# A change to a kernel

A Trainium2 kernel in Tile for eight cores. Each change is traced through the code before it is run; then its result is given, and at the end why.

## The inputs

From the reference program:

~~~python
kernel_name = 'mk_conv_seq_d2_conv_nchw128_r2_482877'
~~~

The reference program's inputs, by name, type and shape, before any split over the cores:

~~~text
x: bfloat16 [8, 64, 64, 64]
L0_conv_k_td: bfloat16 [9, 64, 64]
L0_conv_k_dt: bfloat16 [9, 64, 64]
L0_conv_k_lr: bfloat16 [9, 64, 64]
L0_conv_k_rl: bfloat16 [9, 64, 64]
L1_conv_gn1_w: bfloat16 [64]
L1_conv_gn1_b: bfloat16 [64]
L1_conv_w_qkv: bfloat16 [384, 64]
L1_conv_w_out: bfloat16 [64, 128]
L1_conv_gn2_w: bfloat16 [64]
L1_conv_gn2_b: bfloat16 [64]
~~~

## The kernel

This version passes the check below.

~~~python
import concourse.bass as bass
import concourse.tile as tile
from concourse import mybir
from concourse.replica_groups import get_cc_xor_peer_info
BF = mybir.dt.bfloat16
F32 = mybir.dt.float32
ALU = mybir.AluOpType
ACTF = mybir.ActivationFunctionType
def input_shard_spec():
    return {"x": (("core_a", "core_b", "hbm"), None, None, None)}
def kernel(tc, ins, outs):
    nc = tc.nc
    out = outs[0]
    x = ins["x"]
    kins = [ins["L0_conv_k_td"], ins["L0_conv_k_dt"], ins["L0_conv_k_lr"], ins["L0_conv_k_rl"]]
    g1w, g1b = ins["L1_conv_gn1_w"], ins["L1_conv_gn1_b"]
    g2w, g2b = ins["L1_conv_gn2_w"], ins["L1_conv_gn2_b"]
    wqkv, wout = ins["L1_conv_w_qkv"], ins["L1_conv_w_out"]
    with (
        tc.sbuf_pool(name="sb", bufs=1) as sb,
        tc.sbuf_pool(name="rot", bufs=3) as rot,
        tc.psum_pool(name="psA", bufs=3) as psA,
        tc.psum_pool(name="psT", bufs=1) as psT,
        tc.psum_pool(name="psO", bufs=1) as psO,
    ):
        W = [sb.tile([128, 5, 128], BF, name=f"W{i}") for i in range(4)]
        XR = sb.tile([128, 4098], BF, name="XR")
        xf = x[0].rearrange("c h w -> c (h w)")
        def load_w(i, eng):
            k = kins[i]
            nc.gpsimd.memset(W[i][:], 0.0)
            for pi in range(2):
                for po in range(2):
                    if pi == po:
                        src, d0, n = k[0:9:2], 0, 5
                    elif pi == 1:
                        src, d0, n = k[1:9:2], 0, 4
                    else:
                        src, d0, n = k[1:9:2], 1, 4
                    eng.dma_start(
                        out=W[i][64 * pi : 64 * pi + 64, d0 : d0 + n, 64 * po : 64 * po + 64],
                        in_=src.rearrange("t i o -> i t o"),
                    )
        nc.sync.dma_start(out=XR[0:64, 1 : 1 + 1024], in_=xf[:, 0:1024])
        nc.scalar.dma_start(out=XR[64:128, 0:1024], in_=xf[:, 0:1024])
        load_w(0, nc.sync)
        nc.sync.dma_start(out=XR[0:64, 1 + 1024 : 1 + 4096], in_=xf[:, 1024:4096])
        nc.scalar.dma_start(out=XR[64:128, 1024:4096], in_=xf[:, 1024:4096])
        for i in range(1, 4):
            load_w(i, nc.sync)
        WIN = sb.tile([128, 5, 128], BF, name="WIN")
        WO = sb.tile([64, 128], BF, name="WO")
        nc.gpsimd.memset(WIN[:], 0.0)
        nc.sync.dma_start(out=WIN[:, 0, 0:64], in_=wqkv[0:128, :])
        nc.sync.dma_start(out=WIN[:, 1, 64:128], in_=wqkv[0:128, :])
        nc.sync.dma_start(out=WIN[:, 2, 0:64], in_=wqkv[128:256, :])
        nc.sync.dma_start(out=WIN[:, 3, 64:128], in_=wqkv[128:256, :])
        nc.sync.dma_start(out=WIN[:, 4, 0:64], in_=wqkv[256:384, :])
        nc.sync.dma_start(out=WIN[:, 4, 64:128], in_=wqkv[256:384, :])
        nc.sync.dma_start(out=WO[:], in_=wout[:, :])
        GNP = sb.tile([128, 4], BF, name="GNP")
        for j, v in enumerate((g1w, g1b, g2w, g2b)):
            for e in range(2):
                nc.sync.dma_start(out=GNP[64 * e : 64 * e + 64, j : j + 1], in_=v.rearrange("(c o) -> c o", o=1))
        GN = sb.tile([128, 4], F32, name="GN")
        nc.gpsimd.tensor_copy(out=GN[:], in_=GNP[:])
        IDN = sb.tile([128, 128], BF, name="IDN")
        nc.gpsimd.memset(IDN[:], 1.0)
        nc.gpsimd.affine_select(out=IDN[:], in_=IDN[:], pattern=[[1, 128]], compare_op=ALU.is_equal,
                                fill=0.0, base=0, channel_multiplier=-1)
        HM = sb.tile([128, 4, 32], F32, name="HM")
        nc.gpsimd.memset(HM[:], 1.0)
        nc.gpsimd.affine_select(out=HM[:], in_=HM[:], pattern=[[-32, 4], [0, 32]], compare_op=ALU.is_ge,
                                fill=0.0, base=0, channel_multiplier=1)
        nc.gpsimd.affine_select(out=HM[:], in_=HM[:], pattern=[[32, 4], [0, 32]], compare_op=ALU.is_ge,
                                fill=0.0, base=31, channel_multiplier=-1)
        CB = sb.tile([128, 2, 32, 2], F32, name="CB")
        nc.gpsimd.memset(CB[:], 0.0)
        for base in (0, 64, -64):
            T = sb.tile([128, 2, 32, 2], F32, name=f"CBT{base+64}")
            nc.gpsimd.memset(T[:], 0.25)
            nc.gpsimd.affine_select(out=T[:], in_=T[:], pattern=[[-64, 2], [-2, 32], [0, 2]],
                                    compare_op=ALU.is_ge, fill=0.0, base=-base, channel_multiplier=1)
            nc.gpsimd.affine_select(out=T[:], in_=T[:], pattern=[[64, 2], [2, 32], [0, 2]],
                                    compare_op=ALU.is_ge, fill=0.0, base=1 + base, channel_multiplier=-1)
            nc.gpsimd.tensor_tensor(out=CB[:], in0=CB[:], in1=T[:], op=ALU.add)
        NH = sb.tile([128, 1], F32, name="NH")
        nc.gpsimd.memset(NH[:], -0.5)
        NEG1 = sb.tile([128, 1], F32, name="NEG1")
        nc.gpsimd.memset(NEG1[:], -1.0)
        C1 = sb.tile([128, 128], BF, name="C1")
        nc.gpsimd.memset(C1[:], 1.0 / 128)
        ON = sb.tile([128, 512], BF, name="ON")
        nc.gpsimd.memset(ON[:], 1.0)
        EPS = sb.tile([128, 64], BF, name="EPS")
        nc.gpsimd.memset(EPS[:], 1e-6)
        SEL2 = sb.tile([128, 32, 4, 32], BF, name="SEL2")
        nc.gpsimd.memset(SEL2[:], 1.0)
        nc.gpsimd.affine_select(out=SEL2[:], in_=SEL2[:], pattern=[[-4, 32], [-1, 4], [0, 32]],
                                compare_op=ALU.is_equal, fill=0.0, base=0, channel_multiplier=1)
        BIG = sb.tile([128, 33 * 128], BF, name="BIG")
        nc.gpsimd.memset(BIG[:], 0.0)
        SEL = sb.tile([128, 128], F32, name="SEL")
        nc.gpsimd.memset(SEL[:], 1.0)
        nc.gpsimd.affine_select(out=SEL[:], in_=SEL[:], pattern=[[0, 128]], compare_op=ALU.is_equal,
                                fill=0.0, base=-64, channel_multiplier=1)
        HM4 = HM[:, :, 0]
        XT = sb.tile([128, 16, 2, 128], BF, name="XT")
        nc.gpsimd.memset(XT[:, :, :, 64:128], 1.0)
        WT = sb.tile([128, 5, 128], BF, name="WT")
        WOT = sb.tile([128, 64], BF, name="WOT")
        for j in range(5):
            pt = psT.tile([128, 512], BF, name="pt")
            nc.tensor.transpose(pt[:, 0:128], WIN[:, j, :], IDN[:])
            nc.scalar.copy(out=WT[:, j, :], in_=pt[:, 0:128])
        pt = psT.tile([128, 512], BF, name="pt")
        nc.tensor.transpose(pt[:, 0:64], WO[:], IDN[0:64, 0:64])
        nc.scalar.copy(out=WOT[:], in_=pt[:, 0:64])
        Y1 = sb.tile([128, 64, 32], BF, name="Y1")
        Y2 = sb.tile([128, 64, 32], BF, name="Y2")
        C3 = sb.tile([128, 64, 32], BF, name="C3")
        Y3 = sb.tile([128, 64, 32], BF, name="Y3")
        Z = sb.tile([128, 64, 32], BF, name="Z")
        R = sb.tile([128, 2048], BF, name="R")
        xv = XR[:, 1:4097].rearrange("p (h w t) -> p h w t", w=32, t=2)
        def conv(Wt, src):
            p = psA.tile([128, 512], F32, name="a")
            for n, d in enumerate((0, -1, 1, -2, 2)):
                lo, hi = max(0, -d), 32 - max(0, d)
                nc.tensor.matmul(p[:, lo:hi], Wt[:, d + 2, :], src[:, lo + d : hi + d],
                                 start=(n == 0), stop=(n == 4))
            return p
        def step(Wt, prev, cur, new):
            p = conv(Wt, prev)
            nc.vector.scalar_tensor_tensor(out=new, in0=p[:, 0:32], scalar=0.0, in1=cur,
                                           op0=ALU.max, op1=ALU.add)
        nc.vector.tensor_copy(out=Y1[:, 0, :], in_=xv[:, 0, :, 0])
        for h in range(1, 64):
            step(W[0], Y1[:, h - 1, :], xv[:, h, :, 0], Y1[:, h, :])
        c3v = C3[:].rearrange("p (w t) h -> p w t h", t=2)
        def to_c3(src, h):
            hp, h2 = h % 2, h // 2
            for wp in range(2):
                eng = nc.scalar if wp == 0 else nc.gpsimd
                o = c3v[64 * hp : 64 * hp + 64, :, wp, h2]
                i = src[64 * wp : 64 * wp + 64, h, :]
                if wp == 0:
                    nc.scalar.copy(out=o, in_=i)
                else:
                    nc.gpsimd.tensor_copy(out=o, in_=i)
        to_c3(Y1, 63)
        prev = Y1[:, 63, :]
        for h in range(62, -1, -1):
            step(W[1], prev, Y1[:, h, :], Y2[:, h, :])
            prev = Y2[:, h, :]
            to_c3(Y2, h)
        prev = C3[:, 0, :]
        nc.scalar.copy(out=Y3[:, 0, :], in_=C3[:, 0, :])
        for w in range(1, 64):
            step(W[2], prev, C3[:, w, :], Y3[:, w, :])
            prev = Y3[:, w, :]
        rv = R[:].rearrange("p (h t w) -> p h t w", t=2, w=64)
        ST = sb.tile([128, 2, 16], F32, name="ST")
        def finish_cols(g):
            w0 = 4 * g
            for hp in range(2):
                for a in range(2):
                    o = rv[64 * a : 64 * a + 64, :, hp, w0 : w0 + 4]
                    i = Z[64 * hp : 64 * hp + 64, w0 : w0 + 4, 16 * a : 16 * a + 16].rearrange("p w h -> p h w")
                    nc.gpsimd.tensor_copy(out=o, in_=i)
            zz = Z[:, w0 : w0 + 4, :]
            j1 = rot.tile([128, 4, 32], BF, name="j1")
            j2 = rot.tile([128, 4, 32], BF, name="j2")
            nc.scalar.activation(out=j1[:], in_=zz, func=ACTF.Identity, accum_out=ST[:, 0, g : g + 1])
            nc.scalar.activation(out=j2[:], in_=zz, func=ACTF.Square, accum_out=ST[:, 1, g : g + 1])
            pt = psT.tile([128, 512], BF, name="pt")
            nc.tensor.transpose(pt[:, 0:128], zz.rearrange("p w h -> p (w h)"), IDN[:])
            nc.scalar.copy(out=XT[:, g, :, 0:64], in_=pt[:, 0:128].rearrange("p (e c) -> p e c", e=2))
        nc.scalar.copy(out=Z[:, 63, :], in_=Y3[:, 63, :])
        prev = Y3[:, 63, :]
        for w in range(62, -1, -1):
            step(W[3], prev, Y3[:, w, :], Z[:, w, :])
            prev = Z[:, w, :]
            if w % 4 == 0:
                finish_cols(w // 4)
        def gn_affine(S, n, wcol, bcol, nm):
            pg = psA.tile([128, 512], F32, name="a")
            nc.tensor.matmul(pg[:, 0:2], CB[:].rearrange("p a g t -> p (a g t)"), S, start=True, stop=True)
            m = sb.tile([128, 2], F32, name=nm + "m")
            nc.vector.tensor_scalar(out=m[:], in0=pg[:, 0:2], scalar1=1.0 / n, scalar2=None, op0=ALU.mult)
            v = sb.tile([128, 4], F32, name=nm + "v")
            nc.vector.tensor_tensor(out=v[:, 0:1], in0=m[:, 0:1], in1=m[:, 0:1], op=ALU.mult)
            nc.vector.tensor_tensor(out=v[:, 0:1], in0=m[:, 1:2], in1=v[:, 0:1], op=ALU.subtract)
            nc.vector.tensor_scalar(out=v[:, 3:4], in0=v[:, 0:1], scalar1=1e-5, scalar2=None, op0=ALU.add)
            nc.gpsimd.tensor_tensor(out=v[:, 1:2], in0=v[:, 3:4], in1=NH[:], op=ALU.pow)
            st = sb.tile([128, 2], F32, name=nm + "st")
            nc.vector.tensor_tensor(out=st[:, 0:1], in0=v[:, 1:2], in1=GN[:, wcol : wcol + 1], op=ALU.mult)
            nc.vector.tensor_tensor(out=v[:, 2:3], in0=m[:, 0:1], in1=st[:, 0:1], op=ALU.mult)
            nc.vector.tensor_tensor(out=st[:, 1:2], in0=GN[:, bcol : bcol + 1], in1=v[:, 2:3], op=ALU.subtract)
            return st
        S1 = sb.tile([128, 2], F32, name="S1")
        nc.vector.reduce_sum(S1[:], ST[:], axis=mybir.AxisListType.X)
        st1 = gn_affine(S1[:], 2048.0, 0, 1, "g1")
        XNZ = sb.tile([128, 2048], BF, name="XNZ")
        XNR = sb.tile([128, 2048], BF, name="XNR")
        zf = Z[:].rearrange("p w h -> p (w h)")
        nc.vector.tensor_scalar(out=XNZ[:], in0=zf, scalar1=st1[:, 0:1], scalar2=st1[:, 1:2], op0=ALU.mult, op1=ALU.add)
        nc.vector.tensor_scalar(out=XNR[:], in0=R[:], scalar1=st1[:, 0:1], scalar2=st1[:, 1:2], op0=ALU.mult, op1=ALU.add)
        s2 = sb.tile([128, 1], F32, name="s2")
        nc.scalar.copy(out=s2[0:64, :], in_=st1[0:64, 0:1])
        nc.scalar.copy(out=s2[64:128, :], in_=st1[64:128, 1:2])
        WV = sb.tile([128, 128], F32, name="WV")
        nc.gpsimd.tensor_scalar(out=WV[:], in0=WT[:, 4, :], scalar1=s2[:, 0:1], scalar2=None, op0=ALU.mult)
        def elu1(p, dst):
            e = rot.tile([128, 512], BF, name="e")
            nc.scalar.activation(out=e[:], in_=p[:], func=ACTF.Exp, bias=NEG1[:, 0:1])
            nc.vector.scalar_tensor_tensor(out=dst, in0=e[:], scalar=1.0, in1=p[:], op0=ALU.min, op1=ALU.max)
        KT = sb.tile([128, 8, 512], BF, name="KT")
        Q = sb.tile([128, 8, 512], BF, name="Q")
        pG = psT.tile([128, 512], F32, name="pt")
        wk = WT[:, 2:4, :].rearrange("p a b -> p (a b)")
        for j in range(8):
            p = psA.tile([128, 512], F32, name="a")
            nc.tensor.matmul(p[:], C1[:], ON[:], start=True, stop=False, skip_group_check=True)
            for u in range(2):
                c = 2 * j + u
                nc.tensor.matmul(p[:, 256 * u : 256 * u + 256], XNZ[:, 128 * c : 128 * c + 128],
                                 wk, start=False, stop=(u == 1), skip_group_check=True)
            elu1(p, KT[:, j, :])
            for u in range(2):
                for e in range(2):
                    nc.tensor.matmul(pG[:, 0:128], XT[:, 2 * j + u, e, :], KT[:, j, 256 * u + 128 * e : 256 * u + 128 * e + 128],
                                     start=(j == 0 and u == 0 and e == 0), stop=(j == 7 and u == 1 and e == 1))
        for j in range(8):
            e, b = j % 2, j // 2
            p = psA.tile([128, 512], F32, name="a")
            nc.tensor.matmul(p[:], C1[:], ON[:], start=True, stop=False)
            nc.tensor.matmul(p[:], WT[:, e, :], XNR[:, 512 * b : 512 * b + 512], start=False, stop=True)
            elu1(p, Q[:, j, :])
        GS = sb.tile([128, 128], F32, name="GS")
        nc.vector.tensor_copy(out=GS[:], in_=pG[:, 0:128])
        hm = HM[:].rearrange("p a b -> p (a b)")
        pk = psA.tile([128, 512], F32, name="a")
        nc.tensor.matmul(pk[:, 0:128], WV[:], GS[:], start=True, stop=True)
        nc.tensor.matmul(pk[:, 128:132], GS[:], SEL[:, 0:4], start=True, stop=True, skip_group_check=True)
        nc.vector.tensor_tensor(out=BIG[:, 0 : 132 * 32].rearrange("p (s q) -> p s q", q=132)[:, :, 0:4],
                                in0=pk[:, 128:132].unsqueeze(1).broadcast_to([128, 32, 4]),
                                in1=HM4.unsqueeze(1).broadcast_to([128, 32, 4]), op=ALU.mult)
        KV = sb.tile([128, 128], BF, name="KV")
        nc.vector.tensor_tensor(out=KV[:], in0=pk[:, 0:128], in1=hm, op=ALU.mult)
        M = sb.tile([128, 2, 128], BF, name="M")
        nc.gpsimd.memset(M[:], 0.0)
        pm = psA.tile([128, 512], F32, name="a")
        nc.tensor.matmul(pm[:, 0:64], KV[:], WOT[:], start=True, stop=True)
        nc.scalar.copy(out=M[:, 0, 0:64], in_=pm[:, 0:64])
        nc.scalar.copy(out=M[:, 1, 64:128], in_=pm[:, 0:64])
        ST2 = sb.tile([128, 2, 4], F32, name="ST2")
        PO = []
        RC = sb.tile([128, 2, 64], BF, name="RC")
        for half in range(2):
            pq = psA.tile([128, 512], F32, name="a")
            nc.tensor.matmul(pq[:, 0:64], C1[:], EPS[:], start=True, stop=False)
            for s in range(32):
                nc.tensor.matmul(pq[:, 0:64], BIG[:, 128 * s : 128 * s + 128],
                                 Q[:, 4 * half + s // 8, 64 * (s % 8) : 64 * (s % 8) + 64],
                                 start=False, stop=(s == 31))
            with nc.allow_low_precision(reason="bf16 operand of a matmul"):
                nc.vector.reciprocal(out=RC[:, half], in_=pq[:, 0:64])
            for b in range(2 * half, 2 * half + 2):
                po = psO.tile([128, 512], F32, name=f"o{b}")
                PO.append(po)
                for e in range(2):
                    j = 2 * b + e
                    p = psA.tile([128, 512], F32, name="a")
                    for u in range(8):
                        nc.tensor.matmul(p[:, 64 * u : 64 * u + 64],
                                         SEL2[:, 8 * (j % 4) + u].rearrange("p h d -> p (h d)"), RC[:, half],
                                         start=(u == 0), stop=True, skip_group_check=True)
                    qn = rot.tile([128, 512], BF, name="qn")
                    nc.vector.tensor_tensor(out=qn[:], in0=Q[:, j, :], in1=p[:], op=ALU.mult)
                    nc.tensor.matmul(po[:], M[:, e, :], qn[:], start=(e == 0), stop=(e == 1))
                j1 = rot.tile([128, 512], BF, name="s1")
                j2 = rot.tile([128, 512], BF, name="s2")
                nc.scalar.activation(out=j1[:], in_=po[:], func=ACTF.Identity, accum_out=ST2[:, 0, b : b + 1])
                nc.scalar.activation(out=j2[:], in_=po[:], func=ACTF.Square, accum_out=ST2[:, 1, b : b + 1])
        S2 = sb.tile([128, 2], F32, name="S2")
        nc.vector.reduce_sum(S2[:], ST2[:], axis=mybir.AxisListType.X)
        st2 = gn_affine(S2[:], 2048.0, 2, 3, "g2")
        F = sb.tile([128, 2048], BF, name="F")
        for b in range(4):
            r = R[:, 512 * b : 512 * b + 512]
            f = F[:, 512 * b : 512 * b + 512]
            t = rot.tile([128, 512], BF, name="ft")
            if b % 2 == 0:
                nc.scalar.activation(out=t[:], in_=PO[b][:], func=ACTF.Identity, bias=st2[:, 1:2], scale=st2[:, 0:1])
                nc.vector.tensor_tensor(out=f, in0=t[:], in1=r, op=ALU.add)
            else:
                nc.vector.scalar_tensor_tensor(out=t[:], in0=PO[b][:], scalar=st2[:, 0:1], in1=r, op0=ALU.mult, op1=ALU.add)
                nc.vector.tensor_scalar(out=f, in0=t[:], scalar1=st2[:, 1:2], scalar2=None, op0=ALU.add)
        ALL = sb.tile([128, 8, 2048], BF, name="ALL")
        ov = out.rearrange("b c (a h) w -> b a c (h w)", a=2)
        ET = mybir.EngineType
        def store(b, src):
            for a, eng in ((0, nc.sync), (1, nc.scalar)):
                eng.dma_start(out=ov[b, a], in_=src[64 * a : 64 * a + 64])
        with tc.collective(replica_groups=[list(range(8))], shared_outs=[ALL[:]], sems=7) as cc:
            for arm in tc.SwitchCoreId([ET.Pool, ET.SP, ET.Activation], n=128):
                r = arm.logical % 8
                base = arm.logical - r
                if r == 0:
                    cc.wait_entry_barrier(synchronizes=[ALL[:]])
                    store(0, F[:])
                    for q in range(1, 8):
                        info = get_cc_xor_peer_info(base + q, q)
                        n = bin(info.peer_dma_mask).count("1")
                        cc.wait_inc(cc.sems[q - 1], n, acquire=[ALL[:, q, :]])
                        store(q, ALL[:, q, :])
                else:
                    info = get_cc_xor_peer_info(arm.logical, r)
                    cc.remote_dma(ALL[:, r, :], F[:], remote_sem=cc.sems[r - 1], pid=info.peer_pid,
                                  routing_id=info.peer_routing_id, dma_engine_mask=info.peer_dma_mask)
~~~

## The check

Each version is built for the chip and then run in the instruction-level simulator with its race detector on. The run must end, and the outputs must be finite and agree with the reference within bounds. A version can fail by a data race, a semaphore race, a deadlock, NaN or inf, wrong values, a read of memory that it has not written, or a refusal by the build. The simulator fills memory that was never written with NaN and refuses most reads of bytes that still belong to an earlier tile. Tile gives a tile its slot at its first write; tiles of one tag take their slots in the order in which the code first writes them, while other ready work may be reordered; a deadlock over slots is found when the kernel is built. The race detector takes semaphore waits and drains, with what follows from them, as order. Queue order serves between TensorE's matmuls and transposes, except in the row-tile case below; on another engine it does not order a compute instruction's write after an earlier compute instruction's read, whatever the distance. It also counts as data races, when nothing orders them, two engines on one PSUM bank and 32-partition quadrant, reads included; two matmuls from different row tiles of one tiling mode into one bank and quadrant; and two Pool instructions in which different Q7 cores both read or both write the same 16 partitions, the cores being counted from each operand's start partition. A wait on an engine's compute instruction covers its earlier compute instructions. Most reads of SBUF or PSUM bytes last written under another tensor's name are refused, padding included.

## Change 1, to the kernel above

~~~diff
--- before.py
+++ after.py
@@ -16,6 +16,7 @@
     g1w, g1b = ins["L1_conv_gn1_w"], ins["L1_conv_gn1_b"]
     g2w, g2b = ins["L1_conv_gn2_w"], ins["L1_conv_gn2_b"]
     wqkv, wout = ins["L1_conv_w_qkv"], ins["L1_conv_w_out"]
+    PE = mybir.EngineType.PE
     with (
         tc.sbuf_pool(name="sb", bufs=1) as sb,
         tc.sbuf_pool(name="rot", bufs=3) as rot,
@@ -26,28 +27,20 @@
         W = [sb.tile([128, 5, 128], BF, name=f"W{i}") for i in range(4)]
         XR = sb.tile([128, 4098], BF, name="XR")
         xf = x[0].rearrange("c h w -> c (h w)")
-        def load_w(i, eng):
-            k = kins[i]
-            nc.gpsimd.memset(W[i][:], 0.0)
-            for pi in range(2):
-                for po in range(2):
-                    if pi == po:
-                        src, d0, n = k[0:9:2], 0, 5
-                    elif pi == 1:
-                        src, d0, n = k[1:9:2], 0, 4
-                    else:
-                        src, d0, n = k[1:9:2], 1, 4
-                    eng.dma_start(
-                        out=W[i][64 * pi : 64 * pi + 64, d0 : d0 + n, 64 * po : 64 * po + 64],
-                        in_=src.rearrange("t i o -> i t o"),
-                    )
-        nc.sync.dma_start(out=XR[0:64, 1 : 1 + 1024], in_=xf[:, 0:1024])
-        nc.scalar.dma_start(out=XR[64:128, 0:1024], in_=xf[:, 0:1024])
-        load_w(0, nc.sync)
-        nc.sync.dma_start(out=XR[0:64, 1 + 1024 : 1 + 4096], in_=xf[:, 1024:4096])
-        nc.scalar.dma_start(out=XR[64:128, 1024:4096], in_=xf[:, 1024:4096])
+        def load_w(i):
+            k = kins[i].rearrange("t i o -> i t o")
+            wv = W[i][:].rearrange("p d (q o) -> p (d q) o", q=2)
+            nc.vector.memset(wv[0:64, 9, :], 0.0)
+            nc.vector.memset(wv[64:128, 0, :], 0.0)
+            nc.sync.dma_start(out=wv[0:64, 0:9, :], in_=k)
+            nc.scalar.dma_start(out=wv[64:128, 1:10, :], in_=k)
+        load_w(0)
+        nc.sync.dma_start(out=XR[0:64, 0:512], in_=xf[:, 0:512])
+        nc.scalar.dma_start(out=XR[64:128, 1 : 1 + 512], in_=xf[:, 0:512])
+        nc.sync.dma_start(out=XR[0:64, 512:4096], in_=xf[:, 512:4096])
+        nc.scalar.dma_start(out=XR[64:128, 1 + 512 : 1 + 4096], in_=xf[:, 512:4096])
         for i in range(1, 4):
-            load_w(i, nc.sync)
+            load_w(i)
         WIN = sb.tile([128, 5, 128], BF, name="WIN")
         WO = sb.tile([64, 128], BF, name="WO")
         nc.gpsimd.memset(WIN[:], 0.0)
@@ -109,13 +102,14 @@
         nc.gpsimd.memset(XT[:, :, :, 64:128], 1.0)
         WT = sb.tile([128, 5, 128], BF, name="WT")
         WOT = sb.tile([128, 64], BF, name="WOT")
-        for j in range(5):
+        def wt_transpose(j):
             pt = psT.tile([128, 512], BF, name="pt")
-            nc.tensor.transpose(pt[:, 0:128], WIN[:, j, :], IDN[:])
-            nc.scalar.copy(out=WT[:, j, :], in_=pt[:, 0:128])
-        pt = psT.tile([128, 512], BF, name="pt")
-        nc.tensor.transpose(pt[:, 0:64], WO[:], IDN[0:64, 0:64])
-        nc.scalar.copy(out=WOT[:], in_=pt[:, 0:64])
+            if j < 5:
+                nc.tensor.transpose(pt[:, 0:128], WIN[:, j, :], IDN[:])
+                nc.scalar.copy(out=WT[:, j, :], in_=pt[:, 0:128])
+            else:
+                nc.tensor.transpose(pt[:, 0:64], WO[:], IDN[0:64, 0:64])
+                nc.scalar.copy(out=WOT[:], in_=pt[:, 0:64])
         Y1 = sb.tile([128, 64, 32], BF, name="Y1")
         Y2 = sb.tile([128, 64, 32], BF, name="Y2")
         C3 = sb.tile([128, 64, 32], BF, name="C3")
@@ -129,60 +123,72 @@
                 lo, hi = max(0, -d), 32 - max(0, d)
                 nc.tensor.matmul(p[:, lo:hi], Wt[:, d + 2, :], src[:, lo + d : hi + d],
                                  start=(n == 0), stop=(n == 4))
+            f = psO.tile([128, 512], F32, name="o3")
+            nc.tensor.matmul(f[:, 0:400], Wt[:, 0, :], XR[:, 2:402], start=True, stop=True)
             return p
         def step(Wt, prev, cur, new):
             p = conv(Wt, prev)
             nc.vector.scalar_tensor_tensor(out=new, in0=p[:, 0:32], scalar=0.0, in1=cur,
                                            op0=ALU.max, op1=ALU.add)
-        nc.vector.tensor_copy(out=Y1[:, 0, :], in_=xv[:, 0, :, 0])
-        for h in range(1, 64):
-            step(W[0], Y1[:, h - 1, :], xv[:, h, :, 0], Y1[:, h, :])
         c3v = C3[:].rearrange("p (w t) h -> p w t h", t=2)
         def to_c3(src, h):
             hp, h2 = h % 2, h // 2
             for wp in range(2):
-                eng = nc.scalar if wp == 0 else nc.gpsimd
-                o = c3v[64 * hp : 64 * hp + 64, :, wp, h2]
-                i = src[64 * wp : 64 * wp + 64, h, :]
+                o = c3v[64 - 64 * hp : 128 - 64 * hp, :, wp, h2]
+                i = src[64 - 64 * wp : 128 - 64 * wp, h, :]
                 if wp == 0:
                     nc.scalar.copy(out=o, in_=i)
                 else:
                     nc.gpsimd.tensor_copy(out=o, in_=i)
-        to_c3(Y1, 63)
-        prev = Y1[:, 63, :]
-        for h in range(62, -1, -1):
-            step(W[1], prev, Y1[:, h, :], Y2[:, h, :])
-            prev = Y2[:, h, :]
-            to_c3(Y2, h)
-        prev = C3[:, 0, :]
-        nc.scalar.copy(out=Y3[:, 0, :], in_=C3[:, 0, :])
-        for w in range(1, 64):
-            step(W[2], prev, C3[:, w, :], Y3[:, w, :])
-            prev = Y3[:, w, :]
         rv = R[:].rearrange("p (h t w) -> p h t w", t=2, w=64)
-        ST = sb.tile([128, 2, 16], F32, name="ST")
-        def finish_cols(g):
-            w0 = 4 * g
+        NST = 17
+        ST = sb.tile([128, 2, NST], F32, name="ST")
+        def finish_cols(w0, n, g):
             for hp in range(2):
                 for a in range(2):
-                    o = rv[64 * a : 64 * a + 64, :, hp, w0 : w0 + 4]
-                    i = Z[64 * hp : 64 * hp + 64, w0 : w0 + 4, 16 * a : 16 * a + 16].rearrange("p w h -> p h w")
+                    o = rv[64 * a : 64 * a + 64, :, hp, w0 : w0 + n]
+                    i = Z[64 - 64 * hp : 128 - 64 * hp, w0 : w0 + n, 16 * a : 16 * a + 16].rearrange("p w h -> p h w")
                     nc.gpsimd.tensor_copy(out=o, in_=i)
-            zz = Z[:, w0 : w0 + 4, :]
+            zz = Z[:, w0 : w0 + n, :]
             j1 = rot.tile([128, 4, 32], BF, name="j1")
             j2 = rot.tile([128, 4, 32], BF, name="j2")
-            nc.scalar.activation(out=j1[:], in_=zz, func=ACTF.Identity, accum_out=ST[:, 0, g : g + 1])
-            nc.scalar.activation(out=j2[:], in_=zz, func=ACTF.Square, accum_out=ST[:, 1, g : g + 1])
-            pt = psT.tile([128, 512], BF, name="pt")
-            nc.tensor.transpose(pt[:, 0:128], zz.rearrange("p w h -> p (w h)"), IDN[:])
+            nc.scalar.activation(out=j1[:, 0:n], in_=zz, func=ACTF.Identity, accum_out=ST[:, 0, g : g + 1])
+            nc.scalar.activation(out=j2[:, 0:n], in_=zz, func=ACTF.Square, accum_out=ST[:, 1, g : g + 1])
+        def to_tokens(g):
+            pt = psO.tile([128, 512], BF, name=f"o{g%2}")
+            nc.tensor.transpose(pt[:, 0:128], Z[:, 4 * g : 4 * g + 4, :].rearrange("p w h -> p (w h)"), IDN[:])
             nc.scalar.copy(out=XT[:, g, :, 0:64], in_=pt[:, 0:128].rearrange("p (e c) -> p e c", e=2))
-        nc.scalar.copy(out=Z[:, 63, :], in_=Y3[:, 63, :])
-        prev = Y3[:, 63, :]
-        for w in range(62, -1, -1):
-            step(W[3], prev, Y3[:, w, :], Z[:, w, :])
-            prev = Z[:, w, :]
-            if w % 4 == 0:
-                finish_cols(w // 4)
+        with tc.manual_schedule(engines={PE}):
+            step(W[0], xv[:, 0, :, 0], xv[:, 1, :, 0], Y1[:, 1, :])
+            for h in range(2, 64):
+                step(W[0], Y1[:, h - 1, :], xv[:, h, :, 0], Y1[:, h, :])
+                if h >= 40 and h % 4 == 0:
+                    wt_transpose((h - 40) // 4)
+            nc.gpsimd.tensor_copy(out=Y1[:, 0, :], in_=xv[:, 0, :, 0])
+            to_c3(Y1, 63)
+            prev = Y1[:, 63, :]
+            for h in range(62, -1, -1):
+                step(W[1], prev, Y1[:, h, :], Y2[:, h, :])
+                prev = Y2[:, h, :]
+                to_c3(Y2, h)
+            prev = C3[:, 0, :]
+            nc.gpsimd.tensor_copy(out=Y3[:, 0, :], in_=C3[:, 0, :])
+            for w in range(1, 64):
+                step(W[2], prev, C3[:, w, :], Y3[:, w, :])
+                prev = Y3[:, w, :]
+            nc.scalar.copy(out=Z[:, 63, :], in_=Y3[:, 63, :])
+            prev = Y3[:, 63, :]
+            for w in range(62, -1, -1):
+                step(W[3], prev, Y3[:, w, :], Z[:, w, :])
+                prev = Z[:, w, :]
+                if w % 4 == 0 and w > 0:
+                    finish_cols(w, 4, w // 4)
+                if w == 1:
+                    finish_cols(1, 3, 16)
+                if w % 4 == 2 and w < 60:
+                    to_tokens(w // 4 + 1)
+            finish_cols(0, 1, 0)
+            to_tokens(0)
         def gn_affine(S, n, wcol, bcol, nm):
             pg = psA.tile([128, 512], F32, name="a")
             nc.tensor.matmul(pg[:, 0:2], CB[:].rearrange("p a g t -> p (a g t)"), S, start=True, stop=True)
~~~

### Trace

**Step 1. The diff, hunk by hunk.**
- `PE` is a new name, used by `tc.manual_schedule(engines={PE})`.
- `load_w` writes each `W[i]` by two memsets and two DMAs through the ten-slot view `wv`. The column offsets of `XR` swap between partition halves.
- The six weight transposes become `wt_transpose(j)`, still on `psT` tag `pt`.
- `conv` gains a matmul into a `psO` tile with tag `o3`.
- The first `Y1` copy leaves the head. `to_c3` swaps halves.
- `ST` grows to 17 columns. `finish_cols` takes `w0, n, g`. `to_tokens` uses `psO` tags `o0` and `o1`.
- The four scans move inside the scheduling block. The copies into `Y1[:, 0, :]` and `Y3[:, 0, :]` go to Pool.

**Step 2. Column contents of XR.** `xv` starts at `XR` column 1. The lower half is now `XR[0:64, j] = x[j]`, so `xv` position q holds x[q+1] there. The upper half holds x[q]. With t=0, partitions 0:64 carry the odd column 2w+1 and 64:128 the even column 2w. Previously it was the reverse.

Is an unwritten byte read? Lower column 4096 is never written. The largest column read with t=0 is 1 + 64·63 + 62 = 4095, which the second sync DMA writes. Upper columns 1 to 4096 are all written.

**Step 3. Weight layout under the swap.** Slot 2d+q holds block d, output half q. Lower input rows get tap 2d+q, and upper rows get tap 2d+q−1.
- Odd input to odd output (lower, q=0): tap 2d. The old equal-parity blocks used `k[0:9:2]`, also 2d.
- Odd to even (lower, q=1): tap 2d+1. The old `pi == 1` block gave `k[1:9:2]` from d=0, so 2d+1.
- Even to odd (upper, q=0): tap 2d−1. The old block with `d0 = 1` gave 2(d−1)+1.
- Even to even (upper, q=1): tap 2d.

The holes are lower slot 9 (d=4, q=1) and upper slot 0 (d=0, q=0). Exactly these are zeroed by `nc.vector.memset(wv[0:64, 9, :], 0.0)` and `wv[64:128, 0, :]`. All ten slots are written on both halves, and memsets and DMAs do not overlap. Merging d (stride 128) with q (stride 64) is a regular step. No dtype changes in the DMAs: the old ones also moved `k` into BF on the sync queue.

**Step 4. The extra matmul.** `nc.tensor.matmul(f[:, 0:400], Wt[:, 0, :], XR[:, 2:402], ...)` reads columns 2 to 401, and the first DMAs cover 0:512 lower and 1:513 upper. 400 fp32 columns are 1600 bytes, inside one bank. `f` is never read, so no stale read follows. Does its slot block anything? Each tile's only accessor is that TensorE write, and the next writer is TensorE too. Later, `po` for b=3 takes `o3` with `start=(e == 0)`, which overwrites and clears the bits.

Banks: `psA` 3, `pt` 1, `o0` to `o3` 4, total 8. The old kernel also had 8.

**Step 5. First scan.** The h=1 step uses `xv[:, 0, :, 0]` as `prev`, a step-2 moving operand, legal along the free dimension. h=2 reads `Y1[:, 1, :]`, just written; h=63 reads `Y1[:, 62, :]`. `Y1[:, 0, :]` is first read at h=0 of the second scan as `cur`. The Pool copy precedes that in the code, so Tile places the wait.

`wt_transpose` runs at h=40, 44, 48, 52, 56, 60, giving j=0 to 5. All of `WT` and `WOT` are written before `WV` and `wk` read them.

**Step 6. C3 halves.** For `wp == 0`, the source is partitions 64:128 (even columns). hp=0 goes to 64:128 and hp=1 to 0:64. So C3 upper holds even rows and lower odd rows, the convention `W[2]` and `W[3]` now need. h=63 goes to 0:64 with h2=31, and h=0 to 64:128 with h2=0; every column is filled.

Could the new Pool copy of `C3[:, 0, :]` race with Pool's own writes? Those have `wp == 1`, so they touch odd w only, offsets 32 and up. Column 0 is written by ScalarE, a cross-engine dependency that Tile tracks. The bytes written by the two kinds are disjoint, but the Q7 numbering differs between a 64-start operand and a 128-partition operand, and that rule asks only for the same 16 partitions, so the order there is left to Tile. The `Y1[:, 0, :]` copy likewise shares no bytes with the Pool read of `Y1[0:64, 63, :]`.

**Step 7. finish_cols.** w=60 gives columns 60 to 63, g=15, including the ScalarE copy of `Z[:, 63, :]`. w=4 gives g=1. w=1 gives columns 1 to 3, g=16. The tail call gives column 0, g=0. Columns 0 to 16 of `ST` are each written once, every Z column is counted once, and `reduce_sum` runs over 17. With n=3, `j1[:, 0:n]` and `zz` are both [128, 3, 32].

The copy to R reads `Z[64 - 64 * hp : ...]`, so hp=0 takes the upper half, the even rows. R keeps its old meaning, so `XNR`, the residual and the output are unaffected.

**Step 8. to_tokens.** w=58 gives g=15, w=54 gives 14, w=2 gives 1, and the tail gives 0. At w=58 columns 60 to 63 exist; at w=2 columns 4 to 7 exist; g=0 comes after w=0. Tags alternate o1, o0, ..., o0, each slot freed by the ScalarE copy.

Now e=0 means odd rows. Does that mispair keys and values? `WT[:, 2, :]` is nonzero on rows 0:64 and `WT[:, 3, :]` on 64:128, so KT's e also follows the partition half. `pG` sums over both, so the pairing holds. `CB` groups channels modulo 64 over both halves, so the statistics do not depend on the swap.

**Step 9. Slot cycles under fixed PE order.** In the block each TensorE item depends on earlier TensorE work, DMAs, setup, VectorE and ScalarE results, or VectorE and ScalarE reads of earlier tiles. For `wt_transpose(1)`, the slot waits on the ScalarE copy of j=0, which needs only the j=0 transpose. At w=2, `to_tokens(1)` needs the g=3 copy, long emitted. Nothing waits on a later TensorE item. The body of `manual_schedule` is not printed; the reading as program order on PE fits its name.

**Step 10. Operands and engines.** Pool touches only SBUF. ScalarE and Pool copies starting at 64 or 0 are legal quadrant starts. The 64-row `WO` transpose and the 128-row convolutions write different banks. `psT` `pt` passes to `pG`, first written with `start=True`. `ST` grows by 8 bytes per partition.

**Step 11. Weighing.** No fault survived. The riskiest new access is the lower half of `XR`, whose column 4096 is never written; `xv[:, h, :, 0]` with a top column of 4095 closes it. Some doubt remains over the unprinted scheduling block. The forecast is a pass.

Verdict before the run: it passes the check (chance of passing: 86 in 100).

### Result

The version passed the check.

## Why change 1 passed

A near version read memory that it had not written, or went out of bounds:

~~~text
concourse.bass_interp.WorkerFailure: Worker process crashed during simulation: 1 (exit code 1), 2 (exit code 1), 3 (exit code 1), 4 (exit code 1), 5 (exit code 1), 6 (exit code 1), 7 (exit code 1), 8 (exit code 1)
Worker 1 raised RuntimeError: Attempt to read data for sbuf tensor XR_113 (id: 10) accessed memory that's partially uninitialized
(The other workers' errors are in this exception's `raised`, and on stderr.)
~~~

From that version to this one:

~~~diff
--- before.py
+++ after.py
@@ -125,5 +125,5 @@
                                  start=(n == 0), stop=(n == 4))
             f = psO.tile([128, 512], F32, name="o3")
-            nc.tensor.matmul(f[:, 0:400], Wt[:, 0, :], XR[:, 0:400], start=True, stop=True)
+            nc.tensor.matmul(f[:, 0:400], Wt[:, 0, :], XR[:, 2:402], start=True, stop=True)
             return p
         def step(Wt, prev, cur, new):
~~~

The swap of parity moves the columns of `XR` that nothing writes. Lower partitions now get 0 to 4095. The upper ones get 1 to 4096, from `XR[64:128, 1 : 1 + 512]` and `XR[64:128, 1 + 512 : 1 + 4096]`. So column 0 of partitions 64:128, column 4096 of partitions 0:64 and column 4097 of both halves hold no data.

The most fragile access is the extra matmul in `conv`, whose result is never read but whose operand is. It takes `XR[:, 2:402]`, which lies inside both first loads, 0:512 below and 1:513 above. The near version took `XR[:, 0:400]` and differs in nothing else. Its columns are all written except column 0 of the upper half, and its message names `XR_113` as "partially uninitialized". The two fit exactly, though the message gives no column.

The rule is the check's: a plain matmul's read of memory that was not written fails, even where the value is thrown away.

The scans stay clear too, since `xv[:, h, :, 0]` starts at column 1 and ends at column 4095, which both halves have written. The parity swap is carried through by tap slots `wv[0:64, 0:9, :]` and `wv[64:128, 1:10, :]`, by the reversed halves in `to_c3`, and by `Z[64 - 64 * hp : 128 - 64 * hp, ...]` on the way to `R`.

On a chip. No chip run of this version is shown, and a pass in the simulator leaves that open.

The trace in hindsight. Step 4 decided it: it set "columns 2 to 401" against the first loads, the exact line in which the near version differs. Step 2 listed lower column 4096 as unwritten but left out upper column 0, and step 11 then ranked the lower half as the riskiest access; the near version shows the narrow margin was upper column 0. Step 9 rested on the unprinted `manual_schedule`, read as program order on PE; the pass settles that this build finds no deadlock there, not how the scheduling works.

To carry over. When a change shifts the column offset at which each partition half of a buffer is loaded, list the columns left unwritten in each half and hold every slice against both, dummy operands included.
